# A change to a kernel

A Trainium2 kernel in raw Bass. Each change is traced through the code before it is run; then its result is given, and at the end why.

## The inputs

From the reference program:

~~~python
kernel_name = 'mk_decoder_postln_d1_seqx_r4_838ca9'
~~~

The reference program's inputs, by name, type and shape:

~~~text
x: float32 [2, 512, 1024]
ctx_4096: float32 [2, 1024, 1024]
L0_attn_in_proj_w: float32 [1024, 4096]
L0_attn_conv_w: float32 [2048, 4]
L0_attn_conv_b: float32 [2048]
L0_attn_x_proj_w: float32 [96, 2048]
L0_attn_dt_proj_w: float32 [2048, 64]
L0_attn_dt_bias: float32 [2048]
L0_attn_A_log: float32 [2048, 16]
L0_attn_D_param: float32 [2048]
L0_attn_out_proj_w: float32 [1024, 2048]
L0_attn_dt_ln_w: float32 [64]
L0_attn_B_ln_w: float32 [16]
L0_attn_C_ln_w: float32 [16]
L0_xattn_Wq: float32 [1536, 1024]
L0_xattn_Wk: float32 [384, 1024]
L0_xattn_Wv: float32 [384, 1024]
L0_xattn_Wo: float32 [1024, 1536]
L0_ffn_w1: float32 [3584, 1024]
L0_ffn_w1_scale: float32 [28, 8]
L0_ffn_w3: float32 [3584, 1024]
L0_ffn_w3_scale: float32 [28, 8]
L0_ffn_w2: float32 [1024, 3584]
L0_ffn_w2_scale: float32 [8, 28]
~~~

## The kernel

This version passes the check below. Parts that the changes do not touch are left out, as marked.

~~~python
from contextlib import ExitStack
import numpy as np
import concourse.bass as bass
from concourse import mybir
F32 = mybir.dt.float32
F32R = mybir.dt.float32r
ALU = mybir.AluOpType
ACT = mybir.ActivationFunctionType
AX_X = mybir.AxisListType.X
P = 128
B, L, H = 2, 512, 1024
TOK = B * L
HT = H // P
DIN, NS, R, KC = 2048, 16, 64, 4
IT = DIN // P
E = R + 2 * NS
CTX = 1024
NH, KV, HD = 16, 4, 96
G = NH // KV
S = CTX + L
ST = S // P
# ... lines 22 to 28 left out
TOP = 229344
class Phase:
    def __init__(self, nc):
        self.nc, self.banks, self.sems = nc, ExitStack(), []
    def bank(self, name, shape):
        return self.banks.enter_context(self.nc.psum_tensor(name, shape, F32))
    def sem(self, name):
        self.sems.append(self.nc.alloc_semaphore(name))
        return self.sems[-1]
# ... lines 38 to 43 left out
    def __init__(self, nc, phase, at=BASE):
        self.nc, self.phase, self.at = nc, phase, at
# ... lines 46 to 60 left out
def mamba_in(nc, res, d, xc):
    sb = Arena(nc, "in")
    def sem(n):
        return res.sem("in_" + n)
# ... lines 65 to 101 left out
    par_ld, bc_st = sem("par_ld"), sem("bc_st")
    x_hi_done, x_lo_done = sem("x_hi_done"), sem("x_lo_done")
    w_hi_done, w_lo_done = sem("w_hi_done"), sem("w_lo_done")
    init_done, zeroed = sem("init_done"), sem("zeroed")
# ... lines 106 to 120 left out
    with nc.Block() as block:
# ... lines 122 to 190 left out
        def _(act):
# ... lines 192 to 207 left out
            with act.Fori(0, IT // 2) as j:
                for s in range(2):
# ... lines 210 to 213 left out
                    nc.scalar.activation(xz[s][:, :, KC - 1:], ps[s][:], ACT.Copy).then_inc(left, 1)
                    act.wait_ge(conv_step, 4 * m + 4)
                    nc.scalar.activation(xc4[:, :, m, :], pre[s][:], ACT.Silu).then_inc(xc_done, 1)
                    act.wait_ge(zeroed, 5)
                    act.wait_ge(xproj_done, m)
                    act.wait_ge(xc_done, m + 1)
                    nc.scalar.activation(xc_hi[s][:], xc4[:, :, m, :], ACT.Copy).then_inc(xc_hi_done, 1)
# ... lines 221 to 223 left out
            nc.scalar.activation(ssm, ps_xp, ACT.Copy).then_inc(ssm_done, 1)
# ... lines 225 to 229 left out
            def exponentials(i):
# ... lines 231 to 236 left out
                for s in range(2):
                    act.wait_ge(part_done, 2 * (i + s) + 2)
                    nc.scalar.activation(ee[s][:], ee[s][:], ACT.Exp, scale=-1.0).then_inc(e_done, 1)
# ... lines 240 to 258 left out
        def _(dve):
# ... lines 260 to 265 left out
            nc.vector.memset(zero[:].bitcast(F32), 0.0).then_inc(zeroed, 1)
            nc.vector.memset(xpw_hi[1][:].bitcast(F32), 0.0).then_inc(zeroed, 1)
            nc.vector.memset(xpw_lo[1][:].bitcast(F32), 0.0).then_inc(zeroed, 1)
            nc.vector.memset(xc_hi[1][:].bitcast(F32), 0.0).then_inc(zeroed, 1)
            nc.vector.memset(xc_lo[1][:].bitcast(F32), 0.0).then_inc(zeroed, 1)
# ... lines 271 to 274 left out
            dve.wait_ge(par_ld, 16 * 8)
            with dve.Fori(0, IT // 2) as j:
                for s in range(2):
# ... lines 278 to 285 left out
                    nc.vector.tensor_scalar(acc[s][:], xz[s][:, :, 0:L], cw[:, m, 0:1], cb[:, bass.ds(m, 1)],
                                            ALU.mult, ALU.add).then_inc(conv_step, 1)
                    for t in range(1, KC):
                        a, o = (acc, pre) if t % 2 else (pre, acc)
                        dve.wait_ge(conv_step, 4 * m + t)
                        nc.vector.scalar_tensor_tensor(o[s][:], xz[s][:, :, t:t + L], cw[:, m, t:t + 1], a[s][:],
                                                       ALU.mult, ALU.add).then_inc(conv_step, 1)
# ... lines 293 to 301 left out
            nc.vector.scalar_tensor_tensor(ssm_n, ssm, lnw[:, 0:1], sq, ALU.mult, ALU.mult).then_inc(n_done, 1)
            def softplus(i):
                for s in range(2):
# ... lines 305 to 307 left out
                    nc.vector.tensor_scalar(dd[s][:], ee[s][:], 1.0, -1.0, ALU.add, ALU.add).then_inc(one_done, 1)
# ... lines 309 to 311 left out
                for s in range(2):
                    dve.wait_ge(l_done, i + s + 1)
                    dve.wait_ge(rest_done, i + s + 1)
                    nc.vector.tensor_tensor(dd[s][:], dd[s][:], ll[s][:], ALU.add).then_inc(ln_done, 1)
                for s in range(2):
                    dve.wait_ge(ln_done, i + s + 1)
                    nc.vector.tensor_tensor(dd[s][:], dd[s][:], rl[s][:], ALU.add).then_inc(dt_done, 1)
            with dve.Fori(IT // 2 + 1, IT - 1) as j:
# ... lines 320 to 327 left out
            for s in range(2):
                dve.wait_ge(dt_done, IT - 1 + s)
                dve.wait_ge(u_st[s], 16 * (IT // 2 - 1))
                nc.vector.tensor_tensor(uu[s][:], dd[s][:], xc4[:, :, IT - 2 + s, :], ALU.mult).then_inc(u_done, 1)
        @block.gpsimd
        def _(pool):
            pool.wait_ge(par_ld, 16 * 8)
            pool.wait_ge(zeroed, 5)
            with pool.Fori(0, IT // 2) as j:
# ... lines 337 to 340 left out
            with pool.Fori(0, IT // 2 - 1) as j:
                for s in range(2):
                    pool.wait_ge(dt_done, 2 * j + s + 1)
                    pool.wait_ge(u_st[s], 16 * j)
                    nc.gpsimd.tensor_tensor(uu[s][:], dd[s][:], xc4[:, :, 2 * j + s, :], ALU.mult).then_inc(u_done, 1)
        @block.tensor
        def _(pe):
            def main(m, s):
                pe.wait_ge(w_lo_done, m + 1)
                pe.wait_ge(left, m)
                for k in range(HT):
                    pe.wait_ge(x_lo_done, k + 1)
                    for b in range(B):
                        c = slice(b * L, (b + 1) * L)
# ... lines 355 to 364 left out
            pe.wait_ge(zeroed, 5)
# ... lines 366 to 368 left out
            with pe.Fori(0, IT // 2) as j:
# ... lines 370 to 376 left out
            pe.wait_ge(par_ld, 16 * 8)
# ... lines 378 to 388 left out
            with pe.Fori(IT // 2 + 1, IT - 1) as j:
# ... lines 390 to 395 left out
def mamba_scan(nc, res, d, xc):
    sb = Arena(nc, "scan")
    def sem(n):
        return res.sem("scan_" + n)
    NIT = B * IT
    CG = 4
# ... lines 402 to 474 stand in the diff
            def load_spread(tile, src, done):
                for a in range(CG):
                    sp.dma_start(tile[a * CW:(a + 1) * CW], src.rearrange("(c d) l -> d c l", c=CG)).then_inc(done, 16)
            def load_rows(tile, b, row, done):
# ... lines 479 to 655 stand in the diff
            return res.sem(f"{phase}_ln_{n}")
        self.nc, self.v, self.summed = nc, v, summed
        self.mean_w, self.eps = mean_w, eps
        self.sq = sq
# ... lines 660 to 678 left out
    def add(self, dve, m):
        dve.wait_ge(self.set, 2)
        dve.wait_ge(self.total_done, m)
        self.nc.vector.tensor_tensor(self.total[:], self.total[:], self.tile(m), ALU.add).then_inc(self.total_done, 1)
# ... lines 683 to 688 left out
    def center(self, dve):
        for m in range(HT):
            self.center_tile(dve, m)
            if self.summed and m:
                self.add_square(dve, m - 1)
        if self.summed:
# ... lines 695 to 698 left out
    def add_square(self, dve, m):
# ... lines 700 to 702 left out
        self.nc.vector.tensor_tensor(self.sq_total[:], self.sq_total[:], self.sq[m % 2][:], ALU.add).then_inc(self.sq_used, 1)
    def variance(self, pe):
        if self.summed:
# ... lines 706 to 729 left out
    def scale(self, dve):
# ... lines 731 to 735 left out
        for m in range(self.by_vector):
            self.nc.vector.tensor_tensor(self.tile(m), self.tile(m), self.rstd[:], ALU.mult).then_inc(self.out_done, 1)
    def pool(self, pool):
        pool.wait_ge(self.rstd_done, 1)
        pool.wait_ge(self.c_done, HT)
        for m in range(self.by_vector, HT):
            self.nc.gpsimd.tensor_tensor(self.tile(m), self.tile(m), self.rstd[:], ALU.mult).then_inc(self.out_pool, 1)
    def wait_tile(self, eng, m):
        if m < self.by_vector:
            eng.wait_ge(self.out_done, m + 1)
        else:
            eng.wait_ge(self.out_pool, m - self.by_vector + 1)
# ... lines 748 to 753 left out
def project_norm_qkv(nc, res, d):
    sb = Arena(nc, "mid")
    def sem(n):
        return res.sem("mid_" + n)
    KT = IT
    NSTEP = B * KT
    KW = KV * HD
    KF = KW // P
    QF = NH * HD // P
    NCH = B * S // L
# ... lines 764 to 767 left out
    kb = [sb(f"kb{s}", [P, L]) for s in range(2)]
# ... lines 769 to 792 left out
    ps_k, ps_v, ps_q = ps[:, 0:2], ps[:, 2:4], ps[:, 4:8].rearrange("p (s b) l -> p s b l", s=2)
# ... lines 794 to 804 left out
    k_st = [sem(f"k_st{s}") for s in range(2)]
# ... lines 806 to 810 left out
    kv_hi_done, kv_lo_done = sem("kv_hi_done"), sem("kv_lo_done")
    wq_hi_done, wq_lo_done = sem("wq_hi_done"), sem("wq_lo_done")
    h_hi_done, h_lo_done = sem("h_hi_done"), sem("h_lo_done")
    k_mm, v_mm, kb_done, vb_done = sem("k_mm"), sem("v_mm"), sem("kb_done"), sem("vb_done")
# ... lines 815 to 817 left out
        for i, (first, last) in enumerate(((0, 3), (3, 5), (5, KT // 2 - 1))):
# ... lines 819 to 836 left out
    with nc.Block() as block:
# ... lines 838 to 886 left out
        def _(act):
# ... lines 888 to 935 left out
            def query(m, s):
                act.wait_ge(q_mm, m + 1)
                act.wait_ge(q_st[s], 16 * (m // 2))
                nc.scalar.activation(qb[s][:], ps_q[:, s], ACT.Copy).then_inc(qb_done, 1)
            for free in (kb_done, vb_done, qb_done):
                act.sem_inc(free, 2)
# ... lines 942 to 960 left out
        def _(dve):
# ... lines 962 to 966 left out
            def split_w(b):
                dve.wait_ge(kv_hi_done, b + 1)
# ... lines 969 to 974 left out
            def add(b):
                dve.wait_ge(used, KT * (b + 1) + 1)
                dve.wait_ge(v_ld, 16 * HT)
                for m in (range(HT), (2, 3, 0, 1, *range(4, HT)))[b]:
                    c = v[:, m, b * L:(b + 1) * L]
                    nc.vector.tensor_tensor(c, c, ps[:, m], ALU.add).then_inc(v_done, 1)
# ... lines 981 to 1007 left out
        def _(pool):
            with pool.Fori(0, NSTEP // 2) as j:
                for s in range(2):
                    pool.wait_ge(a_ld[s], 32 * (j + 1))
                    nc.gpsimd.tensor_tensor(a[s][:], a[s][:], gate[s][:], ALU.mult).then_inc(gated, 1)
        @block.tensor
        def _(pe):
# ... lines 1015 to 1022 left out
            def keys(q):
                s = q % 2
                pe.wait_ge(h_lo_done, q + 1)
                for i in range(KF):
                    n = KF * (q - B * CC) + i
                    pe.wait_ge(kb_done, n + 1)
# ... lines 1029 to 1032 left out
                    last.then_inc(k_mm, 1)
# ... lines 1034 to 1043 left out
            pe.sem_inc(used, 1)
            for b in range(B):
                step(KT * b, 0, start=True)
                step(KT * b + 1, 1)
                with pe.Fori(KT // 2 * b + 1, KT // 2 * (b + 1) - 1) as j:
# ... lines 1049 to 1064 left out
            for q in range(3, NCH):
# ... lines 1066 to 1070 left out
            with pe.Fori(0, QF // 2) as j:
# ... lines 1072 to 1079 left out
def attention(nc, res, d):
    sb = Arena(nc, "at")
    def sem(n):
        return res.sem("at_" + n)
# ... lines 1084 to 1086 left out
    NSL = 6
# ... lines 1088 to 1091 left out
    v = sb("v", [P, ST, HD])
# ... lines 1093 to 1095 left out
    v_hi = [sb(f"v_hi{s}", [P, ST, P], F32R) for s in range(2)]
    v_lo = [sb(f"v_lo{s}", [P, ST, P], F32R) for s in range(2)]
    q_hi = [sb(f"q_hi{s}", [HD + 1, L], F32R) for s in range(NQ)]
    q_lo = [sb(f"q_lo{s}", [HD, L], F32R) for s in range(NQ)]
    p = [sb(f"p{s}", [P, L]) for s in range(NSL)]
    p_hi = [sb(f"p_hi{s}", [P, L], F32R) for s in range(NSL)]
    p_lo = [sb(f"p_lo{s}", [P, L], F32R) for s in range(NSL)]
    neg_max = sb("neg_max", [P, QT, HD + 1], F32R)
    ident = sb("ident", [P, P])
# ... lines 1105 to 1107 left out
    NB = S // L
    ps_mx = res.bank("at_ps_mx", [P, NB, L])
    ps_s = [res.bank(f"at_ps_s{s}", [P, L]) for s in range(2)]
    ps_o = [res.bank(f"at_ps_o{s}", [P, L]) for s in range(2)]
    ps_t = res.bank("at_ps_t", [HD + 1, L])
# ... lines 1113 to 1116 left out
    kv_hi_done, kv_lo_done = sem("kv_hi_done"), sem("kv_lo_done")
    q_hi_done, q_lo_done = sem("q_hi_done"), sem("q_lo_done")
    mx_mm, max_done, t_mm, row_done = sem("mx_mm"), sem("max_done"), sem("t_mm"), sem("row_done")
    s_mm, p_hi_done, pv_mm = sem("s_mm"), sem("p_hi_done"), sem("pv_mm")
    exp_done = sem("exp_done")
    p_lo_done = sem("p_lo_done")
    rs_done, on_done = sem("rs_done"), sem("on_done")
    def heads(eng, body):
        with eng.Fori(0, NW // 2) as j:
            for s in range(2):
# ... lines 1127 to 1132 stand in the diff
            def load_kv(w):
                sp.dma_start(k[:], d["k"].rearrange("b (g e) s -> (b g) e s", g=KV)[w]).then_inc(kv_ld, 16)
                sp.dma_start(v[:], d["v"].rearrange("b g p t d -> (b g) p t d")[w]).then_inc(kv_ld, 16)
            def load_q(hd, s):
                sp.dma_start(q[s][:], d["q"].rearrange("b (h e) l -> (b h) e l", h=NH)[hd % NHD]).then_inc(q_ld[s], 16)
            def store(hd, s):
                sp.wait_ge(on_done, 3 * hd + 3)
                sp.dma_start(d["attn"][hd], on[s][:]).then_inc(on_st[s], 16)
            def body(hd, w, g, s):
                if g == 0:
                    sp.wait_ge(kv_lo_done, 2 * w + 2)
                    load_kv((w + 1) % NW)
                sp.wait_ge(q_lo_done, hd + 2)
                load_q(hd + 3, 1 - g % 2)
                store(hd, g % 2)
# ... lines 1148 to 1150 left out
            sp.dma_start(ident[:], d["ident"]).then_inc(id_ld, 16)
            sp.wait_ge(q_lo_done, 1)
            load_q(2, 0)
            heads(sp, body)
            store(NHD, 0)
# ... lines 1156 to 1161 left out
        def _(act):
            def split_kv(w, s, part):
                act.wait_ge(kv_ld, 32 * (w + 1))
                if part < 3:
                    c = slice(part * L, (part + 1) * L)
                    nc.scalar.activation(k_hi[s][0:HD, c], k[:, c], ACT.Copy).then_inc(kv_hi_done, 1)
                else:
                    c = slice((part - 3) * ST // 3, (part - 2) * ST // 3)
                    nc.scalar.activation(v_hi[s][:, c, 0:HD], v[:, c], ACT.Copy).then_inc(kv_hi_done, 1)
            def queries(hd, s):
                act.wait_ge(q_ld[s % 2], 16 * (hd // 2 + 1))
                nc.scalar.activation(q_hi[s][0:HD], q[s % 2][:], ACT.Copy).then_inc(q_hi_done, 1)
            def row(hd, s):
                act.wait_ge(t_mm, hd + 1)
                nc.scalar.activation(q_hi[s][HD:HD + 1], ps_t[HD:HD + 1], ACT.Copy).then_inc(row_done, 1)
            def body(hd, w, g, s):
                for t in range(ST):
                    n = ST * hd + t
                    act.wait_ge(s_mm, n + 1)
                    act.wait_ge(p_lo_done, n + 1)
                    nc.scalar.activation(p[t % NSL][:], ps_s[t % 2][:], ACT.Exp, scale=SCALE).then_inc(exp_done, 1)
                    act.wait_ge(exp_done, n + 3)
                    act.wait_ge(pv_mm, n + 1)
# ... lines 1185 to 1193 stand in the diff
            queries(0, 0)
            for part in range(6):
                split_kv(0, 0, part)
            queries(1, 1)
            act.wait_ge(id_ld, 16)
            nc.scalar.activation(ident_r[:], ident[:], ACT.Copy).then_inc(id_done, 1)
            row(0, 0)
            act.wait_ge(before_done, 1)
            heads(act, body)
# ... lines 1203 to 1209 stand in the diff
                nc.vector.tensor_tensor(v_lo[s][:, :, 0:HD], v[:], f32(v_hi[s][:, :, 0:HD]),
                                        ALU.subtract).then_inc(kv_lo_done, 1)
            def queries(hd, s):
                dve.wait_ge(q_hi_done, hd + 1)
# ... lines 1214 to 1219 left out
            def reciprocals(hd, e):
                dve.wait_ge(pv_mm, NSL + ST * hd)
                dve.wait_ge(on_done, 3 * hd)
                nc.vector.reciprocal(rs[HD:P], ps_o[1 - e][HD:P]).then_inc(rs_done, 1)
            def divide(hd, e):
                dve.wait_ge(rs_done, hd + 1)
                dve.wait_ge(on_st[e], 16 * (hd // 2))
                for c in range(0, HD, NB1):
                    nc.vector.tensor_tensor(on[e][c:c + NB1], ps_o[1 - e][c:c + NB1], rs[HD:P], ALU.mult).then_inc(on_done, 1)
            def body(hd, w, g, s):
                maximum(hd + 1, 0)
                maximum(hd + 1, 1)
                reciprocals(hd, g % 2)
                maximum(hd + 1, 2)
                divide(hd, g % 2)
                maximum(hd + 1, 3)
# ... lines 1236 to 1241 stand in the diff
                nc.vector.memset(k_hi[s][HD:HD + 1].bitcast(F32), 1.0).then_inc(set_done, 1)
            nc.vector.memset(v_hi[0][:, :, HD:P].bitcast(F32), 1.0).then_inc(set_done, 1)
            nc.vector.memset(v_lo[0][:, :, HD:P].bitcast(F32), 0.0).then_inc(set_done, 1)
            dve.wait_ge(set_done, SET)
# ... lines 1246 to 1253 left out
            heads(dve, body)
# ... lines 1255 to 1257 left out
        def _(pool):
            def body(hd, w, g, s):
                for t in range(ST):
                    n = ST * hd + t
                    pool.wait_ge(p_hi_done, n + 1)
                    pool.wait_ge(pv_mm, n + 1)
                    nc.gpsimd.tensor_tensor(p_lo[t % NSL][:], p[t % NSL][:], f32(p_hi[t % NSL][:]),
                                            ALU.subtract).then_inc(p_lo_done, 1)
            for t in range(NSL - LAG, NSL):
# ... lines 1267 to 1270 left out
            pool.sem_inc(p_lo_done, NSL)
            heads(pool, body)
        @block.tensor
        def _(pe):
            def maximum(hd, w, e, s, i):
                if i == 0:
                    pe.wait_ge(q_hi_done, hd + 1)
                    pe.wait_ge(kv_hi_done, 6 * w + 3)
                pe.wait_ge(max_done, QT * hd + i)
                for c in range(NB):
# ... lines 1281 to 1289 left out
            def scores(hd, t, e, s):
                pe.wait_ge(exp_done, ST * hd + t + 1)
                c = slice(t * P, (t + 1) * P)
# ... lines 1293 to 1295 left out
            def values(bank, t, s):
                three_passes(nc, ps_o[bank][:], v_hi[s][:, t], v_lo[s][:, t], p_hi[t % NSL][:], p_lo[t % NSL][:],
                             t == 0, t == ST - 1).then_inc(pv_mm, 1)
            def body(hd, w, g, s):
                e = g % 2
                pe.wait_ge(row_done, hd + 1)
                pe.wait_ge(q_lo_done, hd + 1)
                if g == 0:
                    pe.wait_ge(kv_lo_done, 2 * w + 2)
                for t in range(ST):
                    scores(hd, t, g, s)
                    pe.wait_ge(p_lo_done, NSL + ST * hd + t - LAG + 1)
                    if t < LAG:
                        values(1 - e, ST + t - LAG, s if g else 1 - s)
                    else:
                        if t == LAG:
                            pe.wait_ge(on_done, 3 * hd)
                        values(e, t - LAG, s)
                    if t in (0, 2, 5, 7):
                        nw = w + 1 if g == G - 1 else w
                        maximum(hd + 1, nw, (g + 1) % NQ, 1 - s if g == G - 1 else s, (0, 2, 5, 7).index(t))
                    if t == 10:
                        transposes(hd + 1)
# ... lines 1319 to 1323 left out
            nc.tensor.matmul(ps_o[1][:], v_hi[1][:, 0], p_hi[NSL - 1][:], start=True, stop=False).then_inc(before_done, 1)
            pe.sem_inc(pv_mm, NSL - LAG)
            transposes(0)
            heads(pe, body)
            for t in range(ST - LAG, ST):
                pe.wait_ge(p_lo_done, NSL + ST * (NHD - 1) + t + 1)
                values(1, t, 1)
def attention_out_feed_forward(nc, res, d, attn, out):
# ... lines 1332 to 1334 left out
    sb = Arena(nc, "ff")
    def sem(n):
        return res.sem("ff_" + n)
# ... lines 1338 to 1361 left out
    ps_y = [res.bank(f"ff_ps_y{s}", [P, B, L])[:] for s in range(2)]
# ... lines 1363 to 1392 left out
    with nc.Block() as block:
        @block.sync
        def _(sp):
# ... lines 1396 to 1435 left out
            def chunk(c, tiles, pairs):
                for f in range(tiles):
                    sp.wait_ge(w_lo_done, 2 * (CF * c + f) + 2)
                    load_w(CF * c + f + 2, f % 2)
                with sp.Fori(0, pairs) as j:
                    for s in range(2):
                        sp.wait_ge(w2_lo_done, HT * c + 2 * j + s + 1)
                        sp.dma_start(w2[s][:], d["w_2"][HT * c + 2 * j + s + 2]).then_inc(w2_ld[s], 16)
# ... lines 1444 to 1451 left out
        def _(act):
# ... lines 1453 to 1499 left out
            def chunk(c, last=False):
                for f in range(CF):
                    ff = CF * c + f
                    if f < CF - 1:
                        split_w(ff + 1, 1 - f % 2)
                    else:
                        for s in range(2):
                            split_w2(HT * c + s, s)
                    act.wait_ge(g_mm, ff + 2)
                    act.wait_ge(hf_done, ff)
                    nc.scalar.activation(sg[:], ps_g[:], ACT.Silu).then_inc(sg_done, 1)
                    act.wait_ge(hf_done, ff + 1)
                    act.wait_ge(y_mm, HT * c + 1)
                    nc.scalar.activation(h_hi[:, f], hf[:], ACT.Copy).then_inc(h_hi_done, 1)
                with act.Fori(0, HT // 2 - 1) as j:
                    for s in range(2):
                        split_w2(HT * c + 2 * j + s + 2, s)
                if not last:
                    split_w(CF * c + CF, 0)
# ... lines 1519 to 1527 left out
        def _(dve):
# ... lines 1529 to 1606 left out
            def chunk(c, last=False):
                for f in range(CF):
                    ff = CF * c + f
                    if f < CF - 1:
                        scale_w(ff + 1, 1 - f % 2)
                        rest_w(ff + 1, 1 - f % 2)
                    else:
                        for s in range(2):
                            scale_w2(HT * c + s, s)
                            rest_w2(HT * c + s, s)
                    dve.wait_ge(sg_done, ff + 1)
                    dve.wait_ge(u_mm, ff + 2)
                    dve.wait_ge(h_lo_done, ff)
                    nc.vector.tensor_tensor(hf[:], sg[:], ps_u[:], ALU.mult).then_inc(hf_done, 1)
                    dve.wait_ge(h_hi_done, ff + 1)
                    nc.vector.tensor_tensor(h_lo[:, f], hf[:], f32(h_hi[:, f]), ALU.subtract).then_inc(h_lo_done, 1)
                if last:
                    for b in range(B):
                        ln_y[b].setup()
                    for m in range(HT):
                        if m + 2 < HT:
                            scale_w2(HT * c + m + 2, m % 2)
                        add_y(c, m, m % 2)
                        if m + 2 < HT:
                            rest_w2(HT * c + m + 2, m % 2)
                        dve.wait_ge(y_done, HT * c + m + 2)
                        for b in range(B):
                            ln_y[b].add(dve, m)
                    return
                with dve.Fori(0, HT // 2 - 1) as j:
                    for s in range(2):
                        n = HT * c + 2 * j + s
                        scale_w2(n + 2, s)
                        add_y(c, 2 * j + s, s)
                        rest_w2(n + 2, s)
                scale_w(CF * c + CF, 0)
                rest_w(CF * c + CF, 0)
                for s in range(2):
                    add_y(c, HT - 2 + s, s)
# ... lines 1646 to 1657 left out
        def _(pe):
# ... lines 1659 to 1685 left out
            def chunk(c, tiles):
                for f in tiles:
                    ff = CF * c + f
                    pe.wait_ge(w_lo_done, 2 * ff + 1)
                    pe.wait_ge(sg_done, ff)
                    product(ps_g, f % 2).then_inc(g_mm, 1)
                    pe.wait_ge(w_lo_done, 2 * ff + 2)
                    pe.wait_ge(hf_done, ff)
                    product(ps_u, 2 + f % 2).then_inc(u_mm, 1)
                with pe.Fori(0, HT // 2) as j:
                    for s in range(2):
                        down(c, 2 * j + s, s)
# ... lines 1698 to 1728 left out
def decoder_layer(nc, d):
# ... lines 1730 to 1733 left out
    xc = nc.alloc_sbuf_tensor_at("xc", [P, B * IT, L], F32, offset=TOP - 4 * B * IT * L)
    attn = d["attn"][1:].rearrange("(b h) e l -> b (h e) l", b=B).rearrange("b (i p) l -> i p b l", p=P)
    def phase(f, *args):
        res = Phase(nc)
# ... lines 1738 to 1744 left out
def kernel(**inputs):
# ... lines 1746 to 1756 left out
    arrays = {
# ... lines 1758 to 1782 left out
        "sel": np.tile(np.eye(P // 4, dtype=np.float32), (4, 1)),
# ... lines 1784 to 1792 left out
~~~

## The check

Each version is built for the chip and then run in the instruction-level simulator with its race detector on. The run must end, and the outputs must be finite and agree with the reference within bounds. A version can fail by a data race, a semaphore race, a deadlock, NaN or inf, wrong values, a read of memory that it has not written, or a refusal by the build. The simulator fills memory that was never written with NaN and refuses most reads of bytes that still belong to an earlier tile.

## Change 1, to the kernel above

~~~diff
--- before.py
+++ after.py
@@ -402,73 +402,59 @@
     CW = P // CG
     NB = NS // CG
     NK = NS // 2
-    SL, SG, SA = 4, 4, 2
-    CB = 4
-    NCH = NIT // CB
-    PER_B = NCH // B
+    NP = NK * NIT
+    SL, SG, SA = 4, 4, 3
+    NSUM = NP // 2
     KW = KV * HD
     KF = KW // P
-    TOKS = CTX // PER_B
-    KEYS = tuple(divmod(n, HT) for n in range(KF * HT))
-    assert NB * CB >= len(KEYS) // 2 and NK == 2 * NB and NK % SG == 0
+    TOKS = 256
+    NCH = B * CTX // TOKS
+    BPC = NSUM // NCH
+    KPB = 2
     b_bc = sb("b_bc", [P, B, NB, L])
     c_bc = sb("c_bc", [P, B, NB, L])
     dt = [sb(f"dt{s}", [P, CG, L]) for s in range(2)]
     u = [sb(f"u{s}", [P, CG, L]) for s in range(2)]
     dbx = [sb(f"dbx{s}", [P, 2 * L]) for s in range(SL)]
     g = [sb(f"g{s}", [P, 2 * L]) for s in range(SG)]
-    xs = [sb(f"xs{s}", [P, L]) for s in range(2)]
     yb = [sb(f"yb{s}", [P, L]) for s in range(2)]
-    a_neg = sb("a_neg", [P, NIT, NS])
-    a_exp = sb("a_exp", [P, NIT, NS])
-    d_p = sb("d_p", [P, NIT])
+    a_neg = sb("a_neg", [P, IT, NS])
+    a_exp = sb("a_exp", [P, IT, NS])
+    d_p = sb("d_p", [P, IT])
     ident = sb("ident", [P, P])
     sel = sb("sel", [P, CW])
     d_diag = [sb(f"d_diag{s}", [P, P]) for s in range(2)]
     wk = sb("wk", [P, HT, KW])
     cx = sb("cx", [P, HT, TOKS])
-    kb = sb("kb", [P, TOKS])
+    kb = [sb(f"kb{s}", [P, TOKS]) for s in range(2)]
     assert sb.at <= TOP - 4 * NIT * L
     ps_a = [res.bank(f"scan_ps_a{s}", [P, 2 * L]) for s in range(SA)]
     ps_y = res.bank("scan_ps_y", [P, L])
-    ps_k = res.bank("scan_ps_k", [P, L])
+    ps_x = res.bank("scan_ps_x", [P, L])
     par_ld = sem("par_ld")
     b_ld = [sem(f"b_ld{b}") for b in range(B)]
     c_ld = [sem(f"c_ld{b}") for b in range(B)]
     dt_ld = [sem(f"dt_ld{s}") for s in range(2)]
     u_ld = [sem(f"u_ld{s}") for s in range(2)]
-    xs_ld = [sem(f"xs_ld{s}") for s in range(2)]
     y_st = [sem(f"y_st{s}") for s in range(2)]
     a_exp_done, a_done, diag_done = sem("a_exp_done"), sem("a_done"), sem("diag_done")
-    zeroed = sem("zeroed")
     a_ready, dbx_ready, epi_done = sem("a_ready"), sem("dbx_ready"), sem("epi_done")
     scanned = sem("scanned")
     g_ready, g_pool = sem("g_ready"), sem("g_pool")
     summed = sem("summed")
-    wk_ld, cx_ld, k_mm, kb_done, k_st = sem("wk_ld"), sem("cx_ld"), sem("k_mm"), sem("kb_done"), sem("k_st")
-    SUM0 = 2 * SG
+    wk_ld, cx_ld, k_mm, kb_done = sem("wk_ld"), sem("cx_ld"), sem("k_mm"), sem("kb_done")
+    k_st = [sem(f"k_st{s}") for s in range(2)]
     BY_POOL = (0, NK // 2)
-    BY_DVE = tuple(k for k in range(NK) if k not in BY_POOL)
     BEHIND = SL - 1
-    def dve_pairs(it, k):
-        return len(BY_DVE) * it + sum(j < k for j in BY_DVE)
-    def pool_pairs(it, k):
-        return len(BY_POOL) * it + sum(j < k for j in BY_POOL)
-    def wait_product(eng, it, k):
-        if k in BY_POOL:
-            eng.wait_ge(g_pool, pool_pairs(it, k) + 1)
-        else:
-            eng.wait_ge(g_ready, dve_pairs(it, k) + 1)
-    def blocks(eng, body):
-        def chunk(j, b):
-            for s in range(CB):
-                body(CB * j + s, j, s, b)
-        for b in range(B):
-            chunk(PER_B * b, b)
-            with eng.Fori(PER_B * b + 1, PER_B * (b + 1)) as j:
-                chunk(j, b)
-    def is_first(it):
-        return isinstance(it, int) and it == 0
+    def by_pool(n):
+        return n % NK in BY_POOL
+    def dve_pairs(n):
+        return sum(not by_pool(i) for i in range(n))
+    def pool_pairs(n):
+        return sum(by_pool(i) for i in range(n))
+    def unit_end(q):
+        c, i = divmod(q, KF)
+        return BPC * c + (HT * (i + 1) - 1) // KPB
     with nc.Block() as block:
         @block.sync
         def _(sp):
@@ -479,177 +465,176 @@
                 for a in range(CG):
                     r = row + NB * a
                     sp.dma_start(tile[a * CW:(a + 1) * CW, b], d["bc"][b, r:r + NB].partition_broadcast(CW)).then_inc(done, 16)
-            def load_dt(it, s):
-                load_spread(dt[s], d["dt"][it], dt_ld[s])
-            def load_xs(it, s):
-                sp.dma_start(xs[s][:], xc[:, it]).then_inc(xs_ld[s], 16)
-            def load_u(it, s):
-                load_spread(u[s], d["u"][it], u_ld[s])
-            def store(it, s):
+            def load_dt(it):
+                load_spread(dt[it % 2], d["dt"][it], dt_ld[it % 2])
+            def load_u(it):
+                load_spread(u[it % 2], d["u"][it], u_ld[it % 2])
+            def store(it):
                 sp.wait_ge(epi_done, it + 1)
-                sp.dma_start(d["y"][it], yb[s][:]).then_inc(y_st[s], 16)
+                sp.dma_start(d["y"][it], yb[it % 2][:]).then_inc(y_st[it % 2], 16)
             def load_chunk(c):
-                sp.dma_start(cx[:], d["ctx"][c // 2][:, :, bass.ds((c % 2) * TOKS, TOKS)]).then_inc(cx_ld, 16)
-            def body(it, j, s, last=False):
-                if not is_first(it):
-                    store(it - 1, (s - 1) % 2)
-                if not (last and s >= CB - 2):
-                    sp.wait_ge(a_ready, 2 * NK * it + 2 * NK)
-                    load_dt(it + 2, s % 2)
-                    sp.wait_ge(dbx_ready, NK * it + NK)
-                    load_u(it + 2, s % 2)
-                    sp.wait_ge(summed, SUM0 + CG * NB * it + CG)
-                    load_xs(it + 2, s % 2)
-                if s == CB - 1 and not last:
-                    sp.wait_ge(k_mm, KF * j + KF)
-                    load_chunk(j + 1)
-            load_dt(0, 0)
+                sp.dma_start(cx[:], d["ctx"][c // 2][:, :, (c % 2) * TOKS:(c % 2 + 1) * TOKS]).then_inc(cx_ld, 16)
+            load_dt(0)
             load_rows(b_bc, 0, 0, b_ld[0])
-            load_u(0, 0)
+            load_u(0)
             load_rows(c_bc, 0, NS, c_ld[0])
-            load_xs(0, 0)
-            load_dt(1, 1)
-            load_u(1, 1)
-            load_xs(1, 1)
+            load_dt(1)
+            load_u(1)
             sp.dma_start(wk[:], d["w_k"]).then_inc(wk_ld, 16)
             load_chunk(0)
             load_rows(b_bc, 1, 0, b_ld[1])
             load_rows(c_bc, 1, NS, c_ld[1])
-            for s in range(CB):
-                body(s, 0, s)
-            with sp.Fori(1, NCH - 1) as j:
-                for s in range(CB):
-                    body(CB * j + s, j, s)
-            for s in range(CB):
-                body(NIT - CB + s, NCH - 1, s, last=True)
-            store(NIT - 1, (NIT - 1) % 2)
+            for it in range(NIT):
+                if it:
+                    store(it - 1)
+                if it + 2 < NIT:
+                    sp.wait_ge(a_ready, 3 * NK * (it + 1))
+                    load_dt(it + 2)
+                    sp.wait_ge(dbx_ready, NK * (it + 1))
+                    load_u(it + 2)
+                c, last = divmod(it + 1, NIT // NCH)
+                if last == 0 and c < NCH:
+                    sp.wait_ge(k_mm, KF * c)
+                    load_chunk(c)
+            store(NIT - 1)
             for s in range(2):
                 sp.wait_ge(y_st[s], 16 * NIT // 2)
-            sp.wait_ge(k_st, 16 * KF * NCH)
+                sp.wait_ge(k_st[s], 16 * KF * NCH // 2)
         @block.scalar
         def _(act):
-            def diagonal(it, s):
-                nc.scalar.activation(d_diag[s][:], ident[:], ACT.Copy, scale=d_p[:, bass.ds(it, 1)]).then_inc(diag_done, 1)
-            def store_keys(j, b, i):
-                act.wait_ge(k_mm, KF * j + i + 1)
-                act.wait_ge(k_st, 16 * (KF * j + i))
-                nc.scalar.activation(kb[:], ps_k[:, 0:TOKS], ACT.Copy).then_inc(kb_done, 1)
-                act.wait_ge(kb_done, KF * j + i + 1)
-                act.dma_start(d["k"][b, i * P:(i + 1) * P, bass.ds((j - PER_B * b) * TOKS, TOKS)], kb[:]).then_inc(k_st, 16)
-            def after(it, s):
-                act.wait_ge(summed, SUM0 + CG * NB * it + CG * NB)
-                act.wait_ge(y_st[s], 16 * (it // 2))
-                nc.scalar.activation(yb[s][:], ps_y[:], ACT.Copy).then_inc(epi_done, 1)
-            def body(it, j, s, b):
-                act.wait_ge(dt_ld[s % 2], 16 * CG * (it // 2 + 1))
-                for k in range(NK):
-                    n = NK * it + k
-                    if k == 3 and not is_first(it):
-                        after(it - 1, (s - 1) % 2)
-                    for i in range(KF):
-                        if NK * s + k == 2 * (4 * i + 3) + 6:
-                            store_keys(j, b, i)
-                    if k == 6 and not (isinstance(it, int) and it == NIT - 1):
-                        act.wait_ge(summed, SUM0 + CG * NB * it + CG)
-                        diagonal((it + 1) % NIT, (s + 1) % 2)
-                    act.wait_ge(scanned, SL + n - SA + 1)
-                    for h in range(2):
-                        c = 2 * (k % 2) + h
-                        nc.scalar.activation(ps_a[k % SA][:, h * L + h:(h + 1) * L], dt[s % 2][:, c, h:L], ACT.Exp,
-                                             scale=a_neg[:, it, 2 * k + h:2 * k + h + 1]).then_inc(a_ready, 1)
-            act.dma_start(a_exp[:, 0:IT, :], d["a_log"]).then_inc(par_ld, 16)
-            act.dma_start(a_exp[:, IT:NIT, :], d["a_log"]).then_inc(par_ld, 16)
-            for b in range(B):
-                act.dma_start(d_p[:, b * IT:(b + 1) * IT], d["d_param"]).then_inc(par_ld, 16)
+            def diagonal(it):
+                nc.scalar.activation(d_diag[it % 2][:], ident[:], ACT.Copy, scale=d_p[:, it % IT:it % IT + 1]).then_inc(diag_done, 1)
+            def store_keys(q):
+                c, i = divmod(q, KF)
+                b, at = divmod(c * TOKS, CTX)
+                act.wait_ge(k_mm, q + 1)
+                act.wait_ge(k_st[q % 2], 16 * (q // 2))
+                nc.scalar.activation(kb[q % 2][:], ps_x[:, 0:TOKS], ACT.Copy).then_inc(kb_done, 1)
+                act.wait_ge(kb_done, q + 1)
+                act.dma_start(d["k"][b, i * P:(i + 1) * P, at:at + TOKS], kb[q % 2][:]).then_inc(k_st[q % 2], 16)
+            def after(it):
+                act.wait_ge(summed, CG * NB * (it + 1))
+                act.wait_ge(y_st[it % 2], 16 * (it // 2))
+                nc.scalar.activation(yb[it % 2][:], ps_y[:], ACT.Copy).then_inc(epi_done, 1)
+            def free_a(n):
+                if by_pool(n):
+                    act.wait_ge(scanned, n + 1)
+                else:
+                    act.wait_ge(g_ready, dve_pairs(n) + 1)
+            act.dma_start(a_exp[:], d["a_log"]).then_inc(par_ld, 16)
+            act.dma_start(d_p[:], d["d_param"]).then_inc(par_ld, 16)
             act.dma_start(ident[:], d["ident"]).then_inc(par_ld, 16)
             act.dma_start(sel[:], d["sel"]).then_inc(par_ld, 16)
-            act.wait_ge(par_ld, 16 * 6)
+            act.wait_ge(par_ld, 16 * 4)
             nc.scalar.activation(a_exp[:], a_exp[:], ACT.Exp).then_inc(a_exp_done, 1)
             act.wait_ge(a_exp_done, 1)
             nc.scalar.activation(a_neg[:], a_exp[:], ACT.Copy, scale=-1.0).then_inc(a_done, 1)
             act.wait_ge(a_done, 1)
-            diagonal(0, 0)
-            blocks(act, body)
-            after(NIT - 1, (NIT - 1) % 2)
+            diagonal(0)
+            for n in range(NP):
+                it, k = divmod(n, NK)
+                if k == 0:
+                    act.wait_ge(dt_ld[it % 2], 16 * CG * (it // 2 + 1))
+                if k == 3 and it:
+                    after(it - 1)
+                for q in range(KF * NCH):
+                    if n == 2 * unit_end(q) + 6:
+                        store_keys(q)
+                if k == 6 and it + 1 < NIT:
+                    act.wait_ge(summed, CG * NB * it + CG)
+                    diagonal(it + 1)
+                if n >= SA:
+                    free_a(n - SA)
+                at = ps_a[n % SA]
+                for h in range(2):
+                    c = 2 * (k % 2) + h
+                    e = 2 * k + h
+                    nc.scalar.activation(at[:, h * L + h:(h + 1) * L], dt[it % 2][:, c, h:L], ACT.Exp,
+                                         scale=a_neg[:, it % IT, e:e + 1]).then_inc(a_ready, 1)
+                nc.scalar.activation(at[:, L:L + 1], ident[:, 0:1], ACT.Copy, scale=0.0).then_inc(a_ready, 1)
+            after(NIT - 1)
         @block.vector
         def _(dve):
-            def times_c(n, it, k, b):
-                dve.wait_ge(scanned, SL + n + 1)
-                v = g[k % SG][:].rearrange("p (h l) -> p h l", h=2)
-                nc.vector.tensor_tensor(v, v, c_bc[:, b, k // 2].unsqueeze(1).to_broadcast([P, 2, L]),
+            def times_c(n):
+                dve.wait_ge(scanned, n + 1)
+                if n >= SG:
+                    dve.wait_ge(summed, CG * ((n - SG) // 2 + 1))
+                nc.vector.tensor_tensor(g[n % SG][:].rearrange("p (h l) -> p h l", h=2),
+                                        ps_a[n % SA][:].rearrange("p (h l) -> p h l", h=2),
+                                        c_bc[:, n // (NP // B), n % NK // 2].unsqueeze(1).to_broadcast([P, 2, L]),
                                         ALU.mult).then_inc(g_ready, 1)
-            def body(it, j, s, b):
-                for k in range(NK):
-                    n = NK * it + k
-                    if k % 2 == 0:
-                        dve.wait_ge(summed, SUM0 + 2 * (n - SG) + CG)
-                    dve.wait_ge(dbx_ready, n + 1)
-                    dve.wait_ge(a_ready, 2 * n + 2)
-                    nc.vector.tensor_tensor_scan(g[k % SG][:], ps_a[k % SA][:], dbx[k % SL][:], 0.0,
-                                                 ALU.mult, ALU.add).then_inc(scanned, 1)
-                    if (k - 1) % NK in BY_POOL or (is_first(it) and k == 0):
-                        continue
-                    before = isinstance(it, int) and k == 0
-                    if isinstance(it, int) and it % IT == 0 and k == 2:
-                        dve.wait_ge(c_ld[b], 16 * CG)
-                    times_c(n - 1, it, (k - 1) % NK, (it - 1) // IT if before else b)
-            for s in range(SA):
-                nc.vector.memset(ps_a[s][:, L:L + 1], 0.0).then_inc(zeroed, 1)
-            dve.wait_ge(zeroed, SA)
-            dve.sem_inc(scanned, SL)
-            blocks(dve, body)
-            times_c(NK * NIT - 1, NIT, NK - 1, B - 1)
+            for n in range(NP):
+                dve.wait_ge(dbx_ready, n + 1)
+                dve.wait_ge(a_ready, 3 * n + 3)
+                if by_pool(n) and n >= SG:
+                    dve.wait_ge(summed, CG * ((n - SG) // 2 + 1))
+                out = g[n % SG] if by_pool(n) else ps_a[n % SA]
+                nc.vector.tensor_tensor_scan(out[:], ps_a[n % SA][:], dbx[n % SL][:], 0.0, ALU.mult, ALU.add).then_inc(scanned, 1)
+                if n and not by_pool(n - 1):
+                    if n % (NP // B) == 2:
+                        dve.wait_ge(c_ld[n // (NP // B)], 16 * CG)
+                    times_c(n - 1)
+            times_c(NP - 1)
         @block.gpsimd
         def _(pool):
-            def times_c(it, k, b):
-                v = g[k % SG][:].rearrange("p (h l) -> p h l", h=2)
+            def times_c(n):
+                v = g[n % SG][:].rearrange("p (h l) -> p h l", h=2)
+                b = n // (NP // B)
                 pool.wait_ge(c_ld[b], 16 * CG)
-                pool.wait_ge(scanned, SL + NK * it + k + 1)
-                nc.gpsimd.tensor_tensor(v, v, c_bc[:, b, k // 2].unsqueeze(1).to_broadcast([P, 2, L]),
+                pool.wait_ge(scanned, n + 1)
+                nc.gpsimd.tensor_tensor(v, v, c_bc[:, b, n % NK // 2].unsqueeze(1).to_broadcast([P, 2, L]),
                                         ALU.mult).then_inc(g_pool, 1)
-            def body(it, j, s, b):
-                pool.wait_ge(u_ld[s % 2], 16 * CG * (it // 2 + 1))
-                pool.wait_ge(b_ld[b], 16 * CG)
-                for k in range(NK):
-                    pool.wait_ge(scanned, NK * it + k + 1)
-                    c = 2 * (k % 2)
-                    nc.gpsimd.tensor_tensor(dbx[k % SL][:].rearrange("p (h l) -> p h l", h=2), u[s % 2][:, c:c + 2],
-                                            b_bc[:, b, k // 2].unsqueeze(1).to_broadcast([P, 2, L]),
-                                            ALU.mult).then_inc(dbx_ready, 1)
-                    if k - BEHIND in BY_POOL:
-                        times_c(it, k - BEHIND, b)
-            blocks(pool, body)
+            for n in range(NP):
+                it, k = divmod(n, NK)
+                b = it // IT
+                if k == 0:
+                    pool.wait_ge(u_ld[it % 2], 16 * CG * (it // 2 + 1))
+                    pool.wait_ge(b_ld[b], 16 * CG)
+                if n >= SL:
+                    pool.wait_ge(scanned, n - SL + 1)
+                c = 2 * (k % 2)
+                nc.gpsimd.tensor_tensor(dbx[n % SL][:].rearrange("p (h l) -> p h l", h=2), u[it % 2][:, c:c + 2],
+                                        b_bc[:, b, k // 2].unsqueeze(1).to_broadcast([P, 2, L]),
+                                        ALU.mult).then_inc(dbx_ready, 1)
+                if n >= BEHIND and by_pool(n - BEHIND):
+                    times_c(n - BEHIND)
         @block.tensor
         def _(pe):
-            def body(it, j, s, b):
-                def key_product(n):
-                    i, k = KEYS[n]
-                    if n == 0:
-                        pe.wait_ge(wk_ld, 16)
-                        pe.wait_ge(cx_ld, 16 * (j + 1))
-                    if k == 0:
-                        pe.wait_ge(kb_done, KF * j + i)
-                    last = nc.tensor.matmul(ps_k[:, 0:TOKS], wk[:, k, i * P:(i + 1) * P], cx[:, k], start=k == 0, stop=k == HT - 1)
-                    if k == HT - 1:
-                        last.then_inc(k_mm, 1)
-                pe.wait_ge(epi_done, it)
-                pe.wait_ge(diag_done, it + 1)
-                pe.wait_ge(xs_ld[s % 2], 16 * (it // 2 + 1))
+            def wait_product(n):
+                if by_pool(n):
+                    pe.wait_ge(g_pool, pool_pairs(n) + 1)
+                else:
+                    pe.wait_ge(g_ready, dve_pairs(n) + 1)
+            def key_product(c, m):
+                i, k = divmod(m, HT)
+                q = KF * c + i
+                if m == 0:
+                    pe.wait_ge(wk_ld, 16)
+                    pe.wait_ge(cx_ld, 16 * (c + 1))
+                if k == 0 and q:
+                    pe.wait_ge(kb_done, q)
+                last = nc.tensor.matmul(ps_x[:, 0:TOKS], wk[:, k, i * P:(i + 1) * P], cx[:, k], start=k == 0, stop=k == HT - 1)
+                if k == HT - 1:
+                    last.then_inc(k_mm, 1)
+            pe.wait_ge(par_ld, 16 * 4)
+            for t in range(NSUM):
+                it, m = divmod(t, NB)
+                if m == 0:
+                    if it:
+                        pe.wait_ge(epi_done, it)
+                    pe.wait_ge(diag_done, it + 1)
+                    for c in range(CG):
+                        strip = slice(c * CW, (c + 1) * CW)
+                        nc.tensor.matmul(ps_y[strip], d_diag[it % 2][:, strip], xc[:, it], start=True, stop=False)
+                wait_product(2 * t)
+                wait_product(2 * t + 1)
                 for c in range(CG):
-                    q = slice(c * CW, (c + 1) * CW)
-                    nc.tensor.matmul(ps_y[q], d_diag[s % 2][:, q], xs[s % 2][:], start=True, stop=False)
-                for m in range(NB):
-                    wait_product(pe, it, 2 * m)
-                    wait_product(pe, it, 2 * m + 1)
-                    for c in range(CG):
-                        h = c % 2
-                        nc.tensor.matmul(ps_y[c * CW:(c + 1) * CW], sel[:], g[(2 * m + c // 2) % SG][:, h * L:(h + 1) * L],
-                                         start=False, stop=m == NB - 1).then_inc(summed, 1)
-                    for n in range(2 * (NB * s + m), min(2 * (NB * s + m) + 2, len(KEYS))):
-                        key_product(n)
-            pe.sem_inc(summed, SUM0)
-            pe.wait_ge(par_ld, 16 * 6)
-            blocks(pe, body)
+                    h = c % 2
+                    nc.tensor.matmul(ps_y[c * CW:(c + 1) * CW], sel[:], g[(2 * t + c // 2) % SG][:, h * L:(h + 1) * L],
+                                     start=False, stop=m == NB - 1).then_inc(summed, 1)
+                c, at = divmod(t, BPC)
+                for i in range(KPB * at, min(KPB * (at + 1), KF * HT)):
+                    key_product(c, i)
 class Norm:
     def __init__(self, nc, res, phase, v, mean_w, eps, sq, std, rstd, ps_mean, ps_var, summed=False, shared=0, like=None):
         def sem(n):
@@ -1127,6 +1112,7 @@
                 for g in range(G):
                     body(2 * G * j + G * s + g, 2 * j + s, g, s)
     SET, POOL_SET = 5, 2 + 2 * LAG
+    SPLIT_AT = ((1, 4), (1, 7), (1, 10), (2, 1), (2, 4), (2, 9))
     with nc.Block() as block:
         @block.sync
         def _(sp):
@@ -1185,9 +1171,10 @@
                     nc.scalar.activation(p_hi[t % NSL][:], p[t % NSL][:], ACT.Copy).then_inc(p_hi_done, 1)
                     if t == 6:
                         queries(hd + 2, (g + 2) % NQ)
-                    if 5 <= t <= 10 and g == 1:
-                        act.wait_ge(pv_mm, NSL + ST * G * w)
-                        split_kv(w + 1, 1 - s, t - 5)
+                    if (g, t) in SPLIT_AT:
+                        if SPLIT_AT.index((g, t)) == 0:
+                            act.wait_ge(pv_mm, NSL + ST * G * w)
+                        split_kv(w + 1, 1 - s, SPLIT_AT.index((g, t)))
                     if t == 10:
                         row(hd + 1, (g + 1) % NQ)
             act.sem_inc(exp_done, 2)
@@ -1203,7 +1190,7 @@
         @block.vector
         def _(dve):
             def split_k(w, s):
-                dve.wait_ge(kv_hi_done, 6 * w + 6)
+                dve.wait_ge(kv_hi_done, 6 * w + 3)
                 nc.vector.tensor_tensor(k_lo[s][:], k[:], f32(k_hi[s][0:HD]), ALU.subtract).then_inc(kv_lo_done, 1)
             def split_v(w, s):
                 dve.wait_ge(kv_hi_done, 6 * w + 6)
@@ -1236,6 +1223,7 @@
                 queries(hd + 2, (g + 2) % NQ)
                 if g == 1:
                     split_k(w + 1, 1 - s)
+                if g == 2:
                     split_v(w + 1, 1 - s)
             nc.vector.memset(neg_max[:].bitcast(F32), 0.0).then_inc(set_done, 1)
             for s in range(2):
~~~

### Trace

1. The hunks, in order.
- Scan constants: `NP`=256, `NSUM`=128, `BPC`=16, `SA` 2→3. `xs`, `xs_ld`, `zeroed` and `SUM0` are dropped, `a_neg`, `a_exp` and `d_p` shrink to `IT`, `kb` and `k_st` are doubled, `ps_k` becomes `ps_x`.
- Scan bodies: all five engines are unrolled. Scans of the vector engine's pairs write `ps_a` in place, ScalarE zeroes column `L`, `a_ready` counts 3 per pair, and the matmul reads `xc[:, it]`.
- Attention: `SPLIT_AT` is added.
- ScalarE's six splits move to (1,4), (1,7), (1,10), (2,1), (2,4), (2,9).
- `split_k` waits on `kv_hi_done` 6w+3.
- `split_v` moves to g=2.

2. Space. `ps_a` is [128,1024] fp32, two banks each: 3×2 + `ps_y` + `ps_x` = 8 banks, exactly those of a partition. SBUF loses 4 KiB of `xs` and gains 1 KiB of `kb`.

3. Operands. The scan has one PSUM tensor input (`ps_a`), one SBUF input (`dbx`) and an fp32 output. The Trainium skill, "PSUM — Partial Sum Buffer", allows VectorE 4-byte PSUM writes and at most one PSUM tensor input. `times_c` pairs `ps_a` with SBUF `c_bc`, again one. Output and input of the scan are the identical range, not a shifted overlap. GpSimd touches only `g`, `dbx`, `u`, `b_bc` and `c_bc`, all SBUF. `xc` is fp32 SBUF, the former source of `xs`; the phase boundary after `mamba_in` is left out.

4. Is column `L` zero at every scan? The in-place scan overwrites it. For each n the Exps write `[0:512]` and `[513:1024]`, and `activation(at[:, L:L + 1], ident[:, 0:1], ACT.Copy, scale=0.0)` writes column 512 from finite data loaded under `par_ld` 64 (four DMAs). The three ranges are disjoint and cover the tile, so the removed memset is replaced. `dve.wait_ge(a_ready, 3 * n + 3)` covers all three: 3 at n=0, 768 at n=255.

5. Reuse of `ps_a[n % 3]`. `free_a(n - SA)` waits on the last reader. n=3 frees pair 0, a pool pair whose last reader is the scan: `scanned` 1. n=4 frees pair 1, read last by `times_c(1)`: `g_ready` ≥ `dve_pairs(1)+1` = 1. n=8 frees pair 5: pairs 1, 2, 3 precede it, so 4. Scan to `times_c(n)` on the same engine is closed by `dve.wait_ge(scanned, n + 1)`. ScalarE and VectorE therefore never share a bank unordered.

6. Reuse of `g[n % 4]`. Pair n−4 is read in sum t=(n−4)//2, finished at `summed` 4(t+1). Both VectorE writers wait for that value: scan 4 waits 4, `times_c(6)` waits 8, `times_c(255)` waits 504 of 512. `dbx[n % 4]` waits `scanned` n−3, its previous reader. `c_ld[1]` is awaited at n=130, before `times_c(129)`, the first VectorE product of batch 1; `times_c(127)` indexes batch 0. The last pool product, 252, is issued at n=255.

7. Is there a cycle in the scan? Scan 8 needs `summed` 12, hence products 4 and 5. Product 4 follows `dbx` 7 on GpSimd and needs `scanned` 5; product 5 follows scan 6. Both lie earlier. TensorE at t=4 needs `epi_done` 1, given at ScalarE n=11 after `summed` 16. That needs `times_c(7)`, after scan 8, whose Exps precede n=11. Scan 12 needs `summed` 20, available after that epilogue. `diagonal(it + 1)` at k=6 waits `summed` 16it+4, later than iteration it−1's reads of that `d_diag` slot; matmuls complete in program order according to the Trainium skill, "TensorE: Matmul & The Clock Gate". No cycle forms.

8. Keys. 24 products per chunk run at `at`=0..11, and units end at t=16c+3, +7, +11, matching `unit_end`. Stores come at n=32c+12, +20, +28, the last at 252 < 256. Unit q=1 starts at t=4 and waits `kb_done` 1. ScalarE reaches n=12 needing only `summed` 16, `scanned` 9 and `k_mm` 1, all earlier than that wait. `kb[q % 2]` waits `k_st[q % 2]` 16(q//2), one DMA in flight per semaphore. The final count is 12 stores ×16 = 192 = `16 * KF * NCH // 2`. c=5 gives b=1, offset 256, as the old `(j - PER_B * b) * TOKS` did.

9. Sync queue. `load_chunk(c)` is issued at it=4c−1 after `k_mm` 3c, so `cx` has no reader left. The preceding waits, `a_ready` 24(it+1) and `dbx_ready` 8(it+1), concern pairs up to 32c−1, which depend on sums before t=16c, where TensorE waits `cx_ld` 16(c+1). Those same two waits protect `dt` and `u` from the reload. The wait on `summed` that went away guarded `xs` alone. `it % IT` selects what the doubled tables held.

10. Attention, ScalarE. The wait `pv_mm` ≥ NSL+48w now stands once, at (1,4). `pv_mm` starts at NSL−LAG and gains 48w+LAG with the g=0 calls `values(..., 1 - s)`, the last readers of `v_hi[1 - s]` and `v_lo[1 - s]`. The scores reading slot 1−s of the keys precede those matmuls. The five later splits are issued behind this wait. It is already met during g=0, so moving it from t=5 to t=4 blocks nothing.

11. Attention, VectorE. `split_k` reads `k` and `k_hi[s][0:HD]`, written by parts 0 to 2, so 6w+3 suffices. Its write of `k_lo` inherits step 10's wait through `kv_hi_done`. `split_v` at the end of g=2 waits 6w+6, reached at (2,9), which depends on VectorE work issued earlier in that body. `kv_lo_done` reaches 2(w+1)+2 in g=2. Its waiters, the reload of `k` and `v` and TensorE's `if g == 0` wait, come at the next w. That value implies all six ScalarE reads of `k` and `v` are done. TensorE's `maximum` at g=3 needs 6(w+1)+3, given at (1,10). The VectorE prologue and the closing waits are left out; the totals of both semaphores are unchanged.

12. Weighing. No count, slot or bank fault follows from the printed lines. The riskiest new access is ScalarE rewriting `ps_a[n % SA]` after the in-place scan and its product, closed by `act.wait_ge(g_ready, dve_pairs(n) + 1)` and, in the other direction, `dve.wait_ge(a_ready, 3 * n + 3)`. The residual risk is the build's treatment of an in-place scan with a PSUM output, on which the Trainium skill does not say more than step 3. The version is expected to pass.

Verdict before the run: it passes the check (chance of passing: 85 in 100).

### Result

The version passed the check. It also gave the right result on a Trainium2 chip.

## Why change 1 passed

A near version failed with a data race:

~~~text
PsumBankConflict: PSUM bank conflict (core 0): PE WRITE(scan_ps_x) and the earlier Activation READ(scan_ps_x) both use PSUM bank 7, partitions 0-31, and nothing orders them: the earlier instruction is Activation instruction #217 and engine PE is only synchronized with Activation instructions through #213.
Prior Instruction I-1957 : ACT Activation wait:S[scan_k_st0]>=0 out=[dt.float32@scan_kb0_1470_set:[[256, 128], [1, 256]]] in=[dt.float32@scan_ps_x_set:[[512, 128], [1, 256]], 0, 1, 0] func=ActivationFunctionType.Copy  update:S[scan_kb_done]++1
[cut]
~~~

From that version to this one:

~~~diff
--- before.py
+++ after.py
@@ -431,5 +431,5 @@
     ps_a = [res.bank(f"scan_ps_a{s}", [P, 2 * L]) for s in range(SA)]
     ps_y = res.bank("scan_ps_y", [P, L])
-    ps_x = res.bank("scan_ps_x", [P, 2, TOKS])
+    ps_x = res.bank("scan_ps_x", [P, L])
     par_ld = sem("par_ld")
     b_ld = [sem(f"b_ld{b}") for b in range(B)]
@@ -510,5 +510,5 @@
                 act.wait_ge(k_mm, q + 1)
                 act.wait_ge(k_st[q % 2], 16 * (q // 2))
-                nc.scalar.activation(kb[q % 2][:], ps_x[:, q % 2], ACT.Copy).then_inc(kb_done, 1)
+                nc.scalar.activation(kb[q % 2][:], ps_x[:, 0:TOKS], ACT.Copy).then_inc(kb_done, 1)
                 act.wait_ge(kb_done, q + 1)
                 act.dma_start(d["k"][b, i * P:(i + 1) * P, at:at + TOKS], kb[q % 2][:]).then_inc(k_st[q % 2], 16)
@@ -612,7 +612,7 @@
                     pe.wait_ge(wk_ld, 16)
                     pe.wait_ge(cx_ld, 16 * (c + 1))
-                if k == 0 and q >= 2:
-                    pe.wait_ge(kb_done, q - 1)
-                last = nc.tensor.matmul(ps_x[:, q % 2], wk[:, k, i * P:(i + 1) * P], cx[:, k], start=k == 0, stop=k == HT - 1)
+                if k == 0 and q:
+                    pe.wait_ge(kb_done, q)
+                last = nc.tensor.matmul(ps_x[:, 0:TOKS], wk[:, k, i * P:(i + 1) * P], cx[:, k], start=k == 0, stop=k == HT - 1)
                 if k == HT - 1:
                     last.then_inc(k_mm, 1)
~~~

The exposed place is `ps_x`, one PSUM bank that TensorE writes and ScalarE reads for 24 key units. `pe.wait_ge(kb_done, q)` under `if k == 0 and q` holds unit q's first matmul until ScalarE's copy of unit q−1 has completed, and `act.wait_ge(k_mm, q + 1)` orders the other direction. The earlier kernel had the same guard, `pe.wait_ge(kb_done, KF * j + i)`.

The near version shaped `ps_x` as `[P, 2, TOKS]`: 512 fp32, still one bank. It treated the halves as two buffers and waited for `kb_done` q−1, from q=2 only. The message names a copy into `scan_kb0` with `scan_k_st0>=0`, which is unit 0. The write is likely unit 1, into the other half, with no `kb_done` wait. TensorE's last synchronisation, #213, is likely the `epi_done` copy at n=11: three activations follow it, then #217.

The deciding rule comes from the Trainium skill, "PSUM — Partial Sum Buffer": two engines on one bank and quadrant collide even at disjoint columns, so the guard goes by bank, not by address. The message agrees. The near version on a chip: not run. The passing version gave the right result on a chip.

The trace in hindsight. Steps 4 to 9 carried the pass, but the guard on `ps_x` was missed as such. Step 8 cites the `kb_done` wait only to exclude a deadlock, and step 12 ranks `ps_a` as riskiest.

Step 8 says ScalarE reaches n=12 "needing only `summed` 16, `scanned` 9 and `k_mm` 1". It also waits for `g_ready` 6 at n=10 and `dt_ld[1]` 64 at n=8; both are met earlier, so the conclusion stands.

Step 3 rested on the left-out phase boundary, step 11 on the left-out prologue and closing waits. The result settles step 12's doubt: the build accepts the in-place scan into PSUM, and the chip run was right.

To carry over. When a PSUM tile is shared by a TensorE writer and a ScalarE reader, add up its bytes per partition: slots inside one 2 KiB bank and quadrant are not a double buffer. Check that each matmul group waits for the completion of the latest read of that bank, not of its own slot.
